# A change to a kernel

A Trainium2 kernel in raw Bass. Each change is traced through the code before it is run; then its result is given, and at the end why.

## The inputs

From the reference program:

~~~python
kernel_name = 'mk_xattn_ffn_d4_seqx_r8_c1eb67'
~~~

The reference program's inputs, by name, type and shape:

~~~text
x: float32 [4, 256, 256]
ctx_2048: float32 [4, 1601, 256]
pos_BxS2: int32 [4, 1601]
itok_BxS_4096_4607: int32 [4, 256]
L0_xattn_W_qkv: float32 [768, 256]
L0_xattn_W_o: float32 [256, 256]
L0_xattn_beta_q: float32 []
L0_xattn_beta_k: float32 []
L0_xattn_gate: float32 []
L0_xattn_log_tau: float32 []
L0_ffn_W1: float32 [8, 256, 512]
L0_ffn_b1: float32 [8, 512]
L0_ffn_W2: float32 [8, 512, 512]
L0_ffn_b2: float32 [8, 512]
L0_ffn_W3: float32 [8, 512, 256]
L0_ffn_b3: float32 [8, 256]
L0_ffn_Wg: float32 [256, 8]
L0_ffn_bg: float32 [8]
L1_xattn_Wq: float32 [2048, 256]
L1_xattn_Wk: float32 [512, 256]
L1_xattn_Wv: float32 [512, 256]
L1_xattn_Wo: float32 [256, 2048]
L1_xattn_q_norm_w: float32 [128]
L1_xattn_k_norm_w: float32 [128]
L1_ffn_weight: float32 [256, 256]
L1_ffn_scale_weight: float32 [256]
L1_ffn_bias: float32 [256]
L2_xattn_q_w: float32 [256, 256]
L2_xattn_q_b: float32 [256]
L2_xattn_k_w: float32 [256, 256]
L2_xattn_k_b: float32 [256]
L2_xattn_v_w: float32 [256, 256]
L2_xattn_v_b: float32 [256]
L2_xattn_k_img_w: float32 [256, 256]
L2_xattn_k_img_b: float32 [256]
L2_xattn_v_img_w: float32 [256, 256]
L2_xattn_v_img_b: float32 [256]
L2_xattn_o_w: float32 [256, 256]
L2_xattn_o_b: float32 [256]
L2_xattn_norm_q_w: float32 [256]
L2_xattn_norm_k_w: float32 [256]
L2_xattn_norm_k_img_w: float32 [256]
L2_ffn_Wg: float32 [256, 8]
L2_ffn_W1: float32 [8, 256, 352]
L2_ffn_W3: float32 [8, 256, 352]
L2_ffn_W2: float32 [8, 352, 256]
L2_ffn_sw1: float32 [256, 352]
L2_ffn_sw3: float32 [256, 352]
L2_ffn_sw2: float32 [352, 256]
L3_xattn_Wq: float32 [256, 2048]
L3_xattn_Wk: float32 [256, 512]
L3_xattn_Wv: float32 [256, 512]
L3_xattn_Wo: float32 [2048, 256]
L3_xattn_q_norm_w: float32 [128]
L3_xattn_k_norm_w: float32 [128]
L3_ffn_w_gate: float32 [256, 8]
L3_ffn_w_gate_up: float32 [8, 256, 256]
L3_ffn_w_down: float32 [8, 128, 256]
L3_ffn_w_sh_gate_up: float32 [256, 1024]
L3_ffn_w_sh_down: float32 [512, 256]
~~~

## The kernel

This version passes the check below. Parts that the changes do not touch are left out, as marked.

~~~python
from contextlib import ExitStack
import concourse.bass as bass
import numpy as np
from concourse import mybir
from concourse.alu_op_type import AluOpType as ALU
F32 = mybir.dt.float32
F32R = mybir.dt.float32r
I32 = mybir.dt.int32
U32 = mybir.dt.uint32
ACT = mybir.ActivationFunctionType
AX = mybir.AxisListType
P = 128
B, S, D = 4, 256, 256
CTX = 1601
CTXP = CTX + 1
DC = D // P
QT = S // P
TT = B * QT
CTILES = -(-CTX // P)
CLAST = CTX - (CTILES - 1) * P
TOPK_CTX = 54
# ... lines 22 to 24 left out
class Step:
    def __init__(self, eng, sem):
        self.eng, self.sem, self.n = eng, sem, 0
    def __call__(self, ins):
        self.n += 1
        ins.then_inc(self.sem, 1)
        self.eng.wait_ge(self.sem, self.n)
class Stage:
# ... lines 33 to 39 left out
    def sb(self, name, shape, dt=F32):
        return self.ctx.enter_context(self.nc.sbuf_tensor(f"{self.name}_{name}", shape, dt))
    def sem(self, name):
        s = self.ctx.enter_context(self.nc.semaphore(f"{self.name}_{name}"))
        self.sems.append(s)
        return s
# ... lines 46 to 52 left out
def make_constants(nc, m, load_first, load_weights):
    with Stage(nc, "const") as st:
        made = st.sem("made")
# ... lines 56 to 76 left out
def norm_block(nc, st, m, x_sb, zt_hi, zt_lo, tiles, x_src, sems, scratch, extra_loads=(), name="norm"):
# ... lines 78 to 82 left out
    with nc.Block(name=name) as block:
# ... lines 84 to 92 left out
        def _(dve):
            step = Step(dve, dstep)
# ... lines 95 to 135 left out
def memory_attention(nc, m, w):
    CH = [(a, min(a + 512, CTXP)) for a in range(0, CTXP, 512)]
    ROUNDS = -(-TOPK_CTX // 8)
    AT = (TOPK_CTX - 1) % 8
    TURN = [(c, t0, min(t0 + 4, CTILES)) for t0 in range(0, CTILES, 4) for c in range(DC)]
    NT = len(TURN)
    PT = [(t0, min(t0 + 4, CTILES)) for t0 in range(0, CTILES, 4)]
    FULL = (CTILES - 1) * P
    ITEMS = ([("CX", 0), ("CX", 1), ("NX", 0), ("CX", 2), ("CX", 3)] + [("Q", o) for o in range(DC)]
# ... lines 145 to 150 stand in the diff
        stats, mv, rstd, z = (st.sb("stats", [P, QT, 6]), st.sb("mv", [P, QT, 2]), st.sb("rstd", [P, 2, QT]),
                              st.sb("z", [P, QT, D]))
        rows = [st.sb(f"rows{i}", [P, CTILES, D]) for i in range(3)]
        wf = st.sb("wf", [P, 2, DC * D])
        wr = [st.sb(f"wr{i}", [P, 2, DC * D], F32R) for i in range(2)]
        minus_r = st.sb("minus_r", [P, P], F32R)
        knob = st.sb("knob", [P, 12])
        qt = [st.sb(f"qt{i}", [P, DC, S], F32R) for i in range(2)]
# ... lines 159 to 165 stand in the diff
        ot = [st.sb(f"ot{i}", [P, DC, S], F32R) for i in range(2)]
        wq_in, wo_in, knobs_in, x_in, xs_in, ct_out = [st.sem(n) for n in "wq_in wo_in knobs_in x_in xs_in ct_out".split()]
        rows_in = [st.sem(f"rows_in{i}") for i in range(B)]
# ... lines 169 to 176 stand in the diff
        coef = knob[:, 11:12]
        def number(b, task):
            return b * NI + ITEMS.index(task)
        def ring(i):
            return 4 if i < NI else 2
        def bank(i):
            return m.ps[:, 4 + i % ring(i), :]
        def parts(task):
            kind, k = task
            if kind == "CX":
                c, t0, t1 = TURN[k]
                a, e = t0 * P, min(t1 * P, CTX)
# ... lines 189 to 192 left out
        def load_first(sp):
# ... lines 194 to 198 left out
            sp.dma_start(rows[0][0:CLAST, CTILES - 1, :], w["ctx"][0, FULL:CTX, :]).then_inc(rows_in[0], 16)
# ... lines 200 to 206 left out
        with nc.Block(name="a0_all") as block:
            @block.sync
            def _(sp):
                def load_rows(b):
# ... lines 211 to 214 left out
                    sp.dma_start(rows[b % 3][0:CLAST, CTILES - 1, :], w["ctx"][b, FULL:CTX, :])\
                      .then_inc(rows_in[b], 16)
                def store(b):
                    sp.wait_ge(item_free, number(b, ("CX", NT - 1)) + 1)
# ... lines 219 to 229 left out
                sp.wait_ge(ct_out, 32 * B)
            @block.tensor
            def _(pe):
                def turn(b, task):
                    kind, k = task
                    i = number(b, task)
                    if i >= ring(i):
                        pe.wait_ge(item_free, i - ring(i) + 1)
# ... lines 238 to 258 left out
                    else:
                        pe.wait_ge(w_lo, 1)
                        pe.wait_ge(item_free, number(b, ("NX", 0)) + 1)
# ... lines 262 to 267 left out
                    ins.then_inc(item_ready, 1)
                def rest(b, task):
                    i = number(b, task)
                    (hi, _lo), width = parts(task)
                    if i == NI:
# ... lines 273 to 276 left out
                    pe.wait_ge(item_hi, i + 1)
                    pe.matmul(bank(i)[:, 0:width], minus_r[:, :], hi, start=False, stop=True, skip_group_check=True)\
                      .then_inc(item_rest, 1)
                def items(b):
                    for j, task in enumerate(ITEMS):
                        if b >= 2 and j == LATE:
                            project(b - 2, 1)
                        turn(b, task)
                        if b and j:
                            rest(b, ITEMS[j - 1])
                    if b:
                        rest(b, ITEMS[-1])
                def scores(b, q):
                    if QT * b + q:
                        pe.wait_ge(raw_ok, QT * b + q)
                    elif b == 0:
                        pe.wait_ge(zeroed, 2)
                    for k, (a, e) in enumerate(CH):
                        n = 0
                        if q == 0:
                            pe.wait_ge(item_free, max(number(b, ("Q", DC - 1)), number(b, ("CX", DC * (k + 1) - 1))) + 1)
                        for c in range(DC):
                            for s, v in HALVES:
                                ins = pe.matmul(m.ps[:, k, 0:e - a], qt[s][:, c, q * P:(q + 1) * P],
                                                ct[v][:, c, a:e], start=(n == 0), stop=(n == 3 * DC - 1))
                                n += 1
# ... lines 303 to 309 stand in the diff
                        elif j:
                            pe.wait_ge((o_lo, y_done)[k], j)
                        for t in range(t0, t1):
                            r = P if t < CTILES - 1 else CLAST
                            ins = pe.transpose(m.ps[0:r, 6 + k % 2, (t - t0) * P:(t - t0 + 1) * P],
                                               expd[:, q, t * P:t * P + r], m.ident[:, :])
# ... lines 316 to 334 left out
                items(0)
                scores(0, 0)
                scores(0, 1)
                for b in range(B):
                    if b + 1 < B:
                        items(b + 1)
# ... lines 341 to 344 left out
                    if b + 1 < B:
                        scores(b + 1, 0)
                    project(b, 0)
                    if b + 1 < B:
# ... lines 349 to 351 left out
                project(B - 1, 1)
            @block.scalar
            def _(act):
                def high(b, task):
                    i = number(b, task)
                    (hi, _lo), width = parts(task)
                    act.wait_ge(item_ready, i + 1)
                    if task == ("CX", 0) and b:
                        act.wait_ge(ct_out, 32 * b)
                    act.activation(hi, bank(i)[:, 0:width], ACT.Copy).then_inc(item_hi, 1)
                def low(b, task):
                    i = number(b, task)
# ... lines 364 to 371 stand in the diff
                    if b:
                        low(b, ITEMS[-1])
                def keep(b, q):
# ... lines 375 to 388 stand in the diff
                        r = P if t1 < CTILES else CLAST
                        act.wait_ge(pt_turned, j * len(PT) + k + 1)
                        act.activation(pt[0:r, t0:t1, q * P:(q + 1) * P],
                                       m.ps[0:r, 6 + k % 2, 0:(t1 - t0) * P]
# ... lines 393 to 399 left out
                act.activation(knob[:, 4:5], knob[:, GATE:GATE + 1], ACT.Exp, scale=-1.0).then_inc(kact, 1)
                act.activation(knob[:, 5:6], knob[:, TAU:TAU + 1], ACT.Exp).then_inc(kact, 1)
                act.wait_ge(wq_in, 16)
                act.wait_ge(coef_ok, 1)
                act.activation(wf[:, 0, :], wf[:, 0, :], ACT.Copy, scale=coef).then_inc(w_scaled, 1)
                act.wait_ge(w_scaled, 1)
                act.activation(wr[0][:, 0, :], wf[:, 0, :], ACT.Copy).then_inc(w_hi, 1)
                items(0)
# ... lines 408 to 420 stand in the diff
                    if b + 1 < B:
                        keep(b + 1, 0)
                        keep(b + 1, 1)
                    take_weights(b, 1)
                    take_output(b, 1)
            @block.gpsimd
# ... lines 427 to 436 stand in the diff
                def row_stats(b):
                    for q in range(QT):
                        ins = dve.bn_stats(stats[:, q, :], m.x[:, QT * b + q, :])
                    step(ins)
# ... lines 441 to 444 left out
                def normalise(b):
                    dve.wait_ge(rstd_ok, b + 1)
                    if b:
                        dve.wait_ge(item_ready, number(b - 1, ("NX", 0)) + 1)
                    for q in range(QT):
# ... lines 450 to 472 stand in the diff
                                      m.ps[:, 6, 0:D].rearrange("p (c n) -> p c n", c=DC),
                                      ot[0][:, :, q * P:(q + 1) * P].bitcast(F32), ALU.subtract)\
# ... lines 475 to 480 stand in the diff
                def first_low(task):
                    i = number(0, task)
                    (hi, lo), width = parts(task)
                    dve.wait_ge(item_hi, i + 1)
                    dve.tensor_tensor(lo, bank(i)[:, 0:width], hi.bitcast(F32), ALU.subtract).then_inc(item_free, 1)
# ... lines 486 to 493 left out
                step(dve.reciprocal(knob[:, 7:8], knob[:, 6:7]))
# ... lines 495 to 506 left out
                for b in range(B):
                    for r in range(ROUNDS):
                        largest(b, 0, r)
                        if r == 0 and b + 1 < B:
# ... lines 511 to 527 stand in the diff
KVH, REP = 4, 4
VW = HD + 1
GROUP_TURNS = {
    True: (
        "PR0 N0 R0 PX0", "Q0 R1 Q1", "RA0", "R2 QN0 KV0 KV1", "NZ0 R3 KV2 OX0 QR0", "OX1 QR1 KV3 QN1 QR2",
# ... lines 533 to 554 left out
GROUPS = B * KVH
# ... lines 556 to 582 left out
def grouped_attention(nc, m, name, w, rope):
    tiles = [(t * P, P if t < CTILES - 1 else CLAST, None) for t in range(CTILES)]
    if rope:
        tiles += [(CTX + q * P, P, q) for q in range(QT)]
    KT = len(tiles)
    NK = CTX + (S if rope else 0)
# ... lines 589 to 592 left out
    JG = NJ // NG
# ... lines 594 to 599 left out
    with Stage(nc, name) as st:
# ... lines 601 to 626 left out
        rsum = st.sb("rsum", [P, JG])
# ... lines 628 to 639 left out
        norm_in, zeroed = st.sem("norm_in"), st.sem("zeroed")
        ct_in = [st.sem(f"ct_in{i}") for i in range(2)]
        pos_in, rows_ok, angles, tab_ok = [st.sem(n) for n in "pos_in rows_ok angles tab_ok".split()]
        (x_in, pre0, pre1, pre2, stored, w_hi, w_lo, dstep, pstep, var_ok, nrstd_ok, z_ok,
         item_ready, item_act, item_free, k_scaled, q_scaled, k_ready, q_normed, r_ready, neg_done, diag_done,
         st_ready, exp_done, seeded, pv_done, o_done, x_done, x_copied) = [st.sem(n) for n in (
             "x_in pre0 pre1 pre2 stored w_hi w_lo dstep pstep var_ok nrstd_ok z_ok "
             "item_ready item_act item_free k_scaled q_scaled k_ready q_normed r_ready neg_done diag_done "
             "st_ready exp_done seeded pv_done o_done x_done x_copied").split()]
        pre = (pre0, pre1, pre2)
        def run(label, turns, attend):
            flat = [task for turn in turns for task in turn]
            items = [t for t in flat if t[0] in ("PX", "NX", "KV", "Q", "KX", "QX", "OX", "Y", "NB")]
            number = {task: i for i, task in enumerate(items)}
            acted = {task: i + 1 for i, task in enumerate(t for t in items if t[0] not in ("PX", "Y", "NB"))}
# ... lines 655 to 681 left out
            with nc.Block(name=label) as block:
                @block.sync
                def _(sp):
                    def load_positions(b):
# ... lines 686 to 688 left out
                        sp.dma_start(pos_i[CTILES - 1:CTILES, 0:CLAST],
                                     w["pos"][b:b + 1, full:CTX]).then_inc(pos_in, 16)
# ... lines 691 to 732 left out
                    def XC(g, _i):
                        b = g // KVH + 1
                        if b < B:
# ... lines 736 to 739 left out
                    def KV(g, t):
                        if g % KVH == KVH - 2 and t == CTILES - 1 and g + KVH < GROUPS:
                            sp.wait_ge(item_ready, number[("KV", g, t)] + 1)
                            load_context(g // KVH + 1, 0)
                            load_context(g // KVH + 1, 1)
                    def PR(g, _i):
                        b = g // KVH + 2
                        if b < B:
# ... lines 748 to 758 left out
                    sp.wait_ge(stored, 16 * (B - 1))
                @block.tensor
                def _(pe):
                    def begin(task):
                        i = number[task]
                        if i >= len(ITEM_BANKS):
                            pe.wait_ge(item_free, i - len(ITEM_BANKS) + 1)
                        return m.ps[:, bank(task), :]
                    def PX(g, _i):
                        out = begin(("PX", g, 0))
                        pe.wait_ge(rows_ok, turn_of_batch(g))
                        pe.transpose(out[:, 0:KT], pos_rows[:, :], m.ident[0:KT, 0:KT]).then_inc(item_ready, 1)
                    def NX(g, i):
# ... lines 772 to 777 left out
                        ins.then_inc(item_ready, 1)
                    def KV(g, t):
# ... lines 780 to 794 left out
                        ins.then_inc(item_ready, 1)
                    def Q(g, q):
# ... lines 797 to 799 left out
                        if g in norms and q == 0:
                            pe.wait_ge(item_free, number[norms[g]] + 1)
# ... lines 802 to 808 left out
                        ins.then_inc(item_ready, 1)
                    def KX(g, k):
# ... lines 811 to 817 left out
                        ins.then_inc(item_ready, 1)
                    def QX(g, k):
# ... lines 820 to 825 left out
                        ins.then_inc(item_ready, 1)
                    def OX(g, k):
# ... lines 828 to 831 left out
                        ins.then_inc(item_ready, 1)
                    def Y(g, q):
# ... lines 834 to 836 left out
                        pe.wait_ge(item_free, number[("OX", g, 1)] + 1)
# ... lines 838 to 845 left out
                        ins.then_inc(item_ready, 1)
                    def R(g, r):
# ... lines 848 to 851 left out
                        if r == 8:
                            pe.wait_ge(item_free, number[("KX", g, len(KB) - 1)] + 1)
# ... lines 854 to 859 left out
                    def NB(g, G):
                        out = begin(("NB", g, G))
                        pe.wait_ge(diag_done, diags[("R", g, 7 if G else 15)])
                        pe.matmul(out, m.ones_r[:, :],
                                  diag[:, G * JG:(G + 1) * JG, :].rearrange("p j n -> p (j n)"),
                                  start=True, stop=True).then_inc(item_ready, 1)
# ... lines 866 to 909 left out
                def _(act):
                    def W(g, k):
                        if loaded(g, k):
                            act.wait_ge(pre[k], 16 * loaded(g, k))
                        if k == 2 and ("Y", g, 1) in number:
                            act.wait_ge(item_ready, number[("Y", g, 1)] + 1)
                        act.activation(wr[k][0][:, :], wf[k][:, :], ACT.Copy).then_inc(w_hi, 1)
                    def begin(task):
                        act.wait_ge(item_ready, number[task] + 1)
# ... lines 919 to 921 left out
                    def KV(g, t):
# ... lines 923 to 927 left out
                        act.activation(square[0:r, i % 4, :], src[0:r, 0:HD], ACT.Square,
                                       accum_out=k_sq[0:r, 0, t:t + 1])
                        act.activation(v_rows[(g + 1) % 2][0:r, t, 0:HD], src[0:r, HD:2 * HD], ACT.Copy)\
                           .then_inc(item_act, 1)
                    def Q(g, q):
# ... lines 933 to 937 left out
                        for h in range(REP):
                            i = q * REP + h
                            ins = act.activation(square[:, 4 + h, :], src[:, h * HD:(h + 1) * HD],
                                                 ACT.Square, accum_out=q_sq[:, 0, i:i + 1])
# ... lines 942 to 952 left out
                    def exp(n):
                        r = tiles[n % KT][1]
                        act.wait_ge(st_ready, n + 1)
                        if n >= 3:
                            act.wait_ge(pv_done, n - 2)
                        act.activation(probs[0:r, n % 3, :], m.ps[0:r, 4 + n % 2, :], ACT.Exp)\
                           .then_inc(exp_done, 1)
                    def seed(n):
                        G, t = divmod(n % T, KT)
                        r = tiles[t][1]
                        if t == 0:
                            act.wait_ge(item_free, number[("NB", n // T if G else n // T - 1, G)] + 1)
# ... lines 965 to 973 left out
                    for n, turn in enumerate(turns):
                        if attend:
                            exp(n)
# ... lines 977 to 982 left out
                def _(pool):
                    step = Step(pool, pstep)
# ... lines 985 to 988 left out
                    def KN(g, c):
# ... lines 990 to 994 left out
                        pool.wait_ge(item_free, number[("KV", g, t1 - 1)] + 1)
# ... lines 996 to 998 left out
                    def QN(g, q):
                        if q == 0:
# ... lines 1001 to 1005 left out
                            pool.wait_ge(item_free, number[("Q", g, QT - 1)] + 1)
# ... lines 1007 to 1009 left out
                    def R(g, r):
# ... lines 1011 to 1014 left out
                        if r in (1, 9) and ("NB", g - 1, 1 if r == 1 else 0) in number:
                            pool.wait_ge(item_ready, number[("NB", g - 1, 1 if r == 1 else 0)] + 1)
# ... lines 1017 to 1040 left out
                def _(dve):
                    step = Step(dve, dstep)
# ... lines 1043 to 1046 left out
                    def begin(task):
                        if task in acted:
                            dve.wait_ge(item_act, acted[task])
                        else:
                            dve.wait_ge(item_ready, number[task] + 1)
                        return m.ps[:, bank(task), :]
                    def low(task, dst, hi, width):
                        src = begin(task)
                        dve.tensor_tensor(dst, src[:, 0:width], hi.bitcast(F32), ALU.subtract)\
                           .then_inc(item_free, 1)
# ... lines 1057 to 1074 left out
                    def KV(g, t):
                        r = tiles[t][1]
                        src = begin(("KV", g, t))
                        dve.tensor_tensor(k_rows[0:r, t, :], src[0:r, 0:HD], kw[0:r, :], ALU.mult)\
                           .then_inc(item_free, 1)
                    def Q(g, q):
                        src = begin(("Q", g, q))
                        dve.tensor_tensor(q_rows[:, q, :, :], src.rearrange("p (h n) -> p h n", h=REP),
                                          qw[:, :].unsqueeze(1).to_broadcast([P, REP, HD]), ALU.mult)\
                           .then_inc(item_free, 1)
# ... lines 1085 to 1128 left out
                    def Y(g, q):
                        src = begin(("Y", g, q))
                        dve.tensor_tensor(x_b[:, q, :], x_b[:, q, :], src[:, 0:D], ALU.add).then_inc(item_free, 1)
                        if g % KVH == 0:
                            dve.wait_ge(item_free, number[("Y", g, q)] + 1)
# ... lines 1134 to 1155 left out
                    def NB(g, G):
# ... lines 1157 to 1159 left out
                        dve.tensor_copy(negb[:, G, :], begin(("NB", g, G))).then_inc(item_free, 1)
                    def outputs(k):
# ... lines 1162 to 1164 left out
                        step(dve.reciprocal(rsum[:, :].unsqueeze(2), o[:, :, HD:VW]))
                        if G == 0 and g:
                            dve.wait_ge(item_free, number[("OX", g, 1)] + 1)
                        dve.tensor_tensor(o_rows[:, G * JG:(G + 1) * JG, :], o[:, :, 0:HD],
                                          rsum[:, :].unsqueeze(2).to_broadcast([P, JG, HD]), ALU.mult)\
# ... lines 1170 to 1178 left out
                    def PX(g, _i):
                        src = begin(("PX", g, 0))
                        step(dve.tensor_copy(pos_f[:, :], src[:, 0:KT]))
                        dve.engine_nop().then_inc(item_free, 1)
# ... lines 1183 to 1224 left out
        with nc.Block(name=f"{name}_last") as block:
            @block.sync
            def _(sp):
                sp.wait_ge(x_done, QT)
                sp.dma_start(m.x[:, (B - 1) * QT:B * QT, :], x_b[:, :, :]).then_inc(stored, 16)
                sp.wait_ge(stored, 16)
            @block.tensor
            def _(pe):
                for k in range(2):
                    for i in range(4):
                        ins = pe.transpose(m.ps[:, 2 + k, i * P:(i + 1) * P], o_rows[:, 4 * k + i, :], m.ident[:, :])
                    ins.then_inc(item_ready, 1)
                pe.wait_ge(item_free, 2)
                for q in range(QT):
# ... lines 1239 to 1246 left out
                    ins.then_inc(item_ready, 1)
            @block.scalar
            def _(act):
                for k in range(2):
                    act.wait_ge(item_ready, k + 1)
                    act.activation(ot[0][:, k * 512:(k + 1) * 512], m.ps[:, 2 + k, :], ACT.Copy).then_inc(item_act, 1)
            @block.vector
            def _(dve):
                for k in range(2):
                    dve.wait_ge(item_act, k + 1)
                    dve.tensor_tensor(ot[1][:, k * 512:(k + 1) * 512], m.ps[:, 2 + k, :],
                                      ot[0][:, k * 512:(k + 1) * 512].bitcast(F32), ALU.subtract).then_inc(item_free, 1)
                for q in range(QT):
                    dve.wait_ge(item_ready, 2 + q + 1)
# ... lines 1261 to 1263 left out
TOK = B * S
# ... lines 1265 to 1269 left out
class FfnBase:
    def __init__(self, st, m):
# ... lines 1272 to 1275 left out
        self.nsem = [st.sem("n_" + n) for n in NORM_SEMS]
    def norm(self, nc, st, m, extra=()):
# ... lines 1278 to 1280 left out
class Gates:
    def __init__(self, st):
        self.wg_f = st.sb("wg_f", [P, DC, NE])
        self.wg = [st.sb(f"wg{i}", [P, DC, NE], F32R) for i in range(2)]
        self.bias = st.sb("gate_bias", [P, NE])
# ... lines 1286 to 1294 left out
def gelu_experts(nc, m, w):
    H = 512
    HC = H // P
    NB, BS = SLOT_BLOCKS, SLOT_BLOCK
# ... lines 1299 to 1306 left out
    with Stage(nc, "f0") as st:
# ... lines 1308 to 1327 left out
        after = st.sb("after", [P, NB, NE])
# ... lines 1329 to 1336 left out
        made, dstep, gate_in, var_ok, rstd_ok, z_ok, z_turned, zt_ok, z_hi, z_lo = [
            st.sem(n) for n in "made dstep gate_in var_ok rstd_ok z_ok z_turned zt_ok z_hi z_lo".split()]
        logits, shifted, exped, hot_ok, const_ok, upto_ok, counted, ranked, of_ok, slot_ok, hot_slots_ok = [
            st.sem(n) for n in ("logits shifted exped hot_ok const_ok upto_ok counted ranked of_ok slot_ok "
                                "hot_slots_ok").split()]
        w_in, sent = m.w_in, m.sent
        z_in = [st.sem(f"z_in{i}") for i in range(2)]
        y_out = [st.sem(f"y_out{i}") for i in range(2)]
        w_hi, w_hi2, w_lo, t_ready, zt_hi, zt_lo, h_ready, hi_done, lo_done, full_done, y_ready, y_done = [
            st.sem(n) for n in ("w_hi w_hi2 w_lo t_ready zt_hi zt_lo h_ready hi_done lo_done full_done y_ready "
                                "y_done").split()]
# ... lines 1348 to 1351 left out
        with nc.Block(name="f0_all") as block:
            @block.gpsimd
            def _(pool):
                def fetch_weights(b):
                    if b >= 3:
                        pool.wait_ge(w_lo, split_no(b - 3, 3))
                        pool.wait_ge(hi_done, U * (b - 2))
                        pool.wait_ge(y_done, BQ * (b - 2))
# ... lines 1360 to 1382 left out
                pool.affine_select(out=upper[:, :], in_=upper[:, :], compare_op=ALU.is_ge, fill=-1.0, base=0,
# ... lines 1384 to 1400 left out
            def _(sp):
# ... lines 1402 to 1407 left out
                sp.dma_start(gates.bias[:, :], w["bg"].partition_broadcast(P)).then_inc(gate_in, 16)
# ... lines 1409 to 1411 left out
                for b in range(NB):
                    if b and b + 2 < NB:
                        load_rows(b + 2)
                    sp.wait_ge(y_done, BQ * (b + 1))
# ... lines 1416 to 1420 left out
            def _(pe):
# ... lines 1422 to 1472 left out
                def third(b):
                    pe.wait_ge(w_lo, split_no(b, 3))
                    for q in range(BQ):
                        if b:
                            pe.wait_ge(y_done, BQ * (b - 1) + q + 1)
# ... lines 1478 to 1518 left out
            def _(act):
                def split(b, part):
                    act.wait_ge(w_in[b % 3], 16 * (b // 3 + 1))
                    if b and part == 0:
                        act.wait_ge(h_ready, U * (b - 1) + HC)
                    elif b and part < 3:
                        act.wait_ge(h_ready, U * b)
                    elif b:
                        act.wait_ge(y_ready, BQ * b)
                    act.activation(wr[0][:, cuts[part]:cuts[part + 1]], wf[:, b % 3, cuts[part]:cuts[part + 1]], ACT.Copy)\
                       .then_inc(w_hi2 if part == 2 else w_hi, 1)
# ... lines 1530 to 1532 left out
                def unit(b, l, o):
# ... lines 1534 to 1537 left out
                    bias = wf[:, b % 3, B12 + HC * l + o:B12 + HC * l + o + 1]
                    act.activation(full[:, u % 3, :], m.ps[:, u % 4, 0:BS], ACT.Gelu, bias=bias).then_inc(full_done, 1)
                    act.activation(h[l][0][:, o, :], m.ps[:, u % 4, 0:BS], ACT.Gelu, bias=bias).then_inc(hi_done, 1)
# ... lines 1541 to 1546 left out
                act.activation(gates.prob[:, :, :], gates.logit[:, :, :], ACT.Exp).then_inc(exped, 1)
# ... lines 1548 to 1571 left out
            def _(dve):
                step = Step(dve, dstep)
# ... lines 1574 to 1588 left out
                def split(b, part):
                    if part == 2:
                        dve.wait_ge(w_hi2, b + 1)
                    else:
                        dve.wait_ge(w_hi, 3 * b + min(part, 2) + 1)
                    cols = slice(cuts[part], cuts[part + 1])
                    dve.tensor_tensor(wr[1][:, cols], wf[:, b % 3, cols], wr[0][:, cols].bitcast(F32), ALU.subtract)\
                       .then_inc(w_lo, 1)
# ... lines 1597 to 1606 left out
                def output(b, q):
# ... lines 1608 to 1610 left out
                    dve.tensor_tensor(yb[:, b % 2, q, :], m.ps[:, 4 + q, 0:D], wf[:, b % 3, B3:B3 + D], ALU.add)\
                       .then_inc(y_done, 1)
# ... lines 1613 to 1631 left out
                step(dve.tensor_tensor(gates.logit[:, :, :], m.ps[:, 4, 0:TT * NE].rearrange("p (t e) -> p t e", e=NE),
                                       gates.bias[:, :].unsqueeze(1).to_broadcast([P, TT, NE]), ALU.add))
# ... lines 1634 to 1638 left out
                step(dve.reciprocal(gates.row[:, 1, :], gates.row[:, 0, :]))
# ... lines 1640 to 1643 left out
                for t in range(TT):
                    ins = dve.max_index(out=gates.index[:, t, :], in_max=gates.top[:, t, :],
                                        in_values=gates.prob[:, t, :])
# ... lines 1647 to 1669 left out
                step(dve.tensor_tensor(after[:, :, :], block_f[:, :].unsqueeze(2).to_broadcast([P, NB, NE]),
                                       by_expert(ends, NB), ALU.is_ge))
# ... lines 1672 to 1717 left out
def scaled_linear(nc, m, w):
    with Stage(nc, "f1") as st:
# ... lines 1720 to 1723 left out
        bias = st.sb("bias", [P, D])
        w_full, w_hi, w_lo, y_ready, y_done, dstep = [
            st.sem(n) for n in ("w_full", "w_hi", "w_lo", "y_ready", "y_done", "dstep")]
        f.norm(nc, st, m, [(flat2(wf[:, :, :]), w["w"]), (scale[:, :], w["scale"].partition_broadcast(P)),
                           (bias[:, :], w["bias"].partition_broadcast(P))])
        with nc.Block(name="f1_linear") as block:
            @block.vector
            def _(dve):
# ... lines 1732 to 1736 left out
                step = Step(dve, dstep)
                step(dve.tensor_tensor(f.x[:, :, :], f.x[:, :, :],
                                       bias[:, :].unsqueeze(1).to_broadcast([P, TT, D]), ALU.add))
                for t in range(TT):
                    dve.wait_ge(y_ready, t + 1)
                    dve.tensor_tensor(f.x[:, t, :], f.x[:, t, :], m.ps[:, t, 0:D], ALU.add).then_inc(y_done, 1)
# ... lines 1743 to 1758 left out
def silu_experts(nc, m, w, out):
# ... lines 1760 to 1763 left out
    with Stage(nc, "f3") as st:
# ... lines 1765 to 1774 left out
        arrived = [st.sem(f"w_in{i}") for i in range(3)]
        wg_in, dstep, var_ok, rstd_ok, z_ok, turned, zt_hi, zt_lo, wg_split, iota_ok = [
            st.sem(n) for n in "wg_in dstep var_ok rstd_ok z_ok turned zt_hi zt_lo wg_split iota_ok".split()]
        logits, taken, shifted, exped, w_hi, w_lo, gu_ready, silu_done, full_done, h_hi, h_lo, y_ready, y_done, moved = [
            st.sem(n) for n in ("logits taken shifted exped w_hi w_lo gu_ready silu_done full_done h_hi h_lo y_ready "
# ... lines 1780 to 1788 left out
        with nc.Block(name="f3_all") as block:
            @block.sync
            def _(sp):
# ... lines 1792 to 1800 left out
                for t in range(0, TT, 2):
                    sp.wait_ge(y_done, TT * NE + t + 2)
# ... lines 1803 to 1805 left out
            def _(pe):
# ... lines 1807 to 1839 left out
                def down(u, hf):
# ... lines 1841 to 1843 left out
                    for t in range(hf * HT, (hf + 1) * HT):
                        if u >= SHARED:
                            pe.wait_ge(y_done, outputs_before(u, t))
# ... lines 1847 to 1865 left out
            def _(act):
# ... lines 1867 to 1870 left out
                def split(u):
                    act.wait_ge(arrived[u % 3], 16 * (u // 3 + 1))
                    if u >= 3:
                        act.wait_ge(gu_ready, 2 * u - 1)
                    act.activation(wr[0][:, u % 3, :], wf[:, u % 3, :], ACT.Copy).then_inc(w_hi, 1)
# ... lines 1876 to 1891 left out
                for i in range(2 * N):
# ... lines 1893 to 1897 left out
                    if i == 1:
                        act.wait_ge(shifted, 1)
                        act.activation(gates.prob[:, :, :], gates.logit[:, :, :], ACT.Exp).then_inc(exped, 1)
# ... lines 1901 to 1903 left out
                def split(u):
                    pool.wait_ge(w_hi, u + 1)
                    pool.tensor_tensor(wr[1][:, u % 3, :], wf[:, u % 3, :], wr[0][:, u % 3, :].bitcast(F32),
                                       ALU.subtract).then_inc(w_lo, 1)
# ... lines 1908 to 1924 left out
            def _(dve):
# ... lines 1926 to 1986 left out
                def outputs(u, hf):
                    for t in range(hf * HT, (hf + 1) * HT):
                        dve.wait_ge(y_ready, TT * (u - SHARED + 1) + (t | 1) + 1)
                        if u >= SHARED:
                            dve.wait_ge(y_done, TT * (u - SHARED) + t + 1)
# ... lines 1992 to 1996 left out
                        ins.then_inc(y_done, 1)
# ... lines 1998 to 2019 left out
def capacity_experts(nc, m, w):
# ... lines 2021 to 2023 left out
    HC = len(SIZES)
# ... lines 2025 to 2028 left out
    with Stage(nc, "f2") as st:
# ... lines 2030 to 2055 left out
        arrived = [st.sem(f"w_in{i}") for i in range(N)]
        expert_in = [st.sem(f"expert_in{i}") for i in range(EPB)]
        wg_in, dstep, var_ok, rstd_ok, z_ok, turned, zt_hi, zt_lo, wg_split, made, const_ok = [
            st.sem(n) for n in "wg_in dstep var_ok rstd_ok z_ok turned zt_hi zt_lo wg_split made const_ok".split()]
        logits, taken, shifted, exped, w_hi, w_lo, gu_ready, silu_done, full_done, h_hi, h_lo, y_ready, y_done = [
            st.sem(n) for n in ("logits taken shifted exped w_hi w_lo gu_ready silu_done full_done h_hi h_lo y_ready "
                                "y_done").split()]
        zr_hi, zr_lo, first_ok, ranked, flat_ok, fb_ready, fb_ok, hot_ok, sent, xd_ok = [
            st.sem(n) for n in "zr_hi zr_lo first_ok ranked flat_ok fb_ready fb_ok hot_ok sent xd_ok".split()]
        e_gate, e_up, e_silu, hid_ok, oe_ready, oe_hi, oe_lo, dt_ok, dt_used, c_ready, c_done = [
            st.sem(n) for n in "e_gate e_up e_silu hid_ok oe_ready oe_hi oe_lo dt_ok dt_used c_ready c_done".split()]
# ... lines 2067 to 2072 left out
        with nc.Block(name="f2_all") as block:
# ... lines 2074 to 2090 left out
            def _(pe):
# ... lines 2092 to 2124 left out
                def down(u, hf):
                    r = SIZES[u]
                    pe.wait_ge(h_lo, 2 * u + hf + 1)
                    for t in range(hf * HT, (hf + 1) * HT):
                        if u * TT + t >= 2:
                            pe.wait_ge(y_done, u * TT + t - 1)
# ... lines 2131 to 2182 left out
                def send_back(e):
                    if e == 0:
                        pe.wait_ge(fb_ok, 1)
                        pe.wait_ge(y_done, N * TT)
# ... lines 2187 to 2233 left out
                def split(u):
                    act.wait_ge(arrived[u], 16)
                    act.activation(wr[0][:, u, :], wf[:, u, :], ACT.Copy).then_inc(w_hi, 1)
# ... lines 2237 to 2287 left out
                def split(u):
                    pool.wait_ge(w_hi, u + 1)
                    pool.tensor_tensor(wr[1][:, u, :], wf[:, u, :], wr[0][:, u, :].bitcast(F32), ALU.subtract)\
                        .then_inc(w_lo, 1)
# ... lines 2292 to 2527 left out
def image_text_attention(nc, m, w):
# ... lines 2529 to 2536 left out
    KT = len(tiles)
# ... lines 2538 to 2558 left out
    with Stage(nc, "a2") as st:
# ... lines 2560 to 2585 left out
        small_in, ct_in, zeroed, w_hi, w_lo, dstep, pstep = [
# ... lines 2587 to 2597 left out
        ox_ready, o_taken, rows_ok, or_ready, or_hi, or_lo, y_ready, y_done, xb_done = [
# ... lines 2599 to 2622 left out
        with nc.Block(name="a2_all") as block:
# ... lines 2624 to 2791 left out
            def _(act):
# ... lines 2793 to 2798 left out
                def SQ(b, t):
# ... lines 2800 to 2808 left out
                    act.activation(square[0:r, n % 2, :], k_rows[0:r, t, :], ACT.Square,
                                   accum_out=sq[0:r, 0, t:t + 1]).then_inc(sq_done, 1)
                def QQ(b, q):
# ... lines 2812 to 2817 left out
                    act.activation(square[:, 2 + q, :], q_rows[:, q, :], ACT.Square,
                                   accum_out=sq[:, 0, KT + q:KT + q + 1]).then_inc(qq_done, 1)
# ... lines 2820 to 2885 left out
            def _(pool):
# ... lines 2887 to 2891 left out
                def inverse(a, e):
                    step(pool.tensor_scalar(sq[:, 1, a:e], sq[:, 0, a:e], 1.0 / D, 1e-6, ALU.mult, ALU.add))
                    return pool.tensor_tensor(sq[:, 2, a:e], sq[:, 1, a:e], m.nhalf[:, 0:1].to_broadcast([P, e - a]),
                                              ALU.pow)
# ... lines 2896 to 3183 left out
~~~

## The check

Each version is built for the chip and then run in the instruction-level simulator with its race detector on. The run must end, and the outputs must be finite and agree with the reference within bounds. A version can fail by a data race, a semaphore race, a deadlock, NaN or inf, wrong values, a read of memory that it has not written, or a refusal by the build. The simulator fills memory that was never written with NaN and refuses most reads of bytes that still belong to an earlier tile.

## Change 1, to the kernel above

~~~diff
--- before.py
+++ after.py
@@ -145,6 +145,7 @@
              + [("CX", k) for k in range(4, NT)])
     NI = len(ITEMS)
     LATE = 5
+    EXP_AT = 6
     with Stage(nc, "a0") as st:
         zt = [st.sb(f"zt{i}", [P, DC, S], F32R) for i in range(2)]
         ct = [st.sb(f"ct{i}", [P, DC, CTXP], F32R) for i in range(2)]
@@ -159,7 +160,8 @@
         negm = st.sb("negm", [P, QT])
         raw = [st.sb(f"raw{i}", [P, QT, CTX]) for i in range(2)]
         work = st.sb("work", [P, CTX])
-        best = st.sb("best", [P, 8])
+        best = st.sb("best", [P, 2, 8])
+        kept = st.sb("kept", [P, CTX])
         expd = st.sb("expd", [P, QT, CTX])
         rsum = st.sb("rsum", [P, 2, QT])
         pt = st.sb("pt", [P, CTILES, S])
@@ -169,8 +171,9 @@
         first_rows = [st.sem(f"first_rows{i}") for i in range(len(PT) - 1)]
         w_scaled, w_hi, w_lo, kact, dstep, zeroed, coef_ok, var_ok, rstd_ok, z_ok = [
             st.sem(n) for n in "w_scaled w_hi w_lo kact dstep zeroed coef_ok var_ok rstd_ok z_ok".split()]
-        item_ready, item_hi, item_rest, item_free, s_ready, raw_ok, neg_ok, exp_ok, mask_ok = [
-            st.sem(n) for n in "item_ready item_hi item_rest item_free s_ready raw_ok neg_ok exp_ok mask_ok".split()]
+        item_ready, item_hi, item_rest, item_free, s_ready, raw_ok, neg_ok, exp_ok, top_ok = [
+            st.sem(n) for n in "item_ready item_hi item_rest item_free s_ready raw_ok neg_ok exp_ok top_ok".split()]
+        pstep, kept_ok, inv_ok = [st.sem(n) for n in "pstep kept_ok inv_ok".split()]
         minus_ok, pt_turned, pt_ok, o_ready, o_hi, o_lo, y_ready, y_done = [
             st.sem(n) for n in "minus_ok pt_turned pt_ok o_ready o_hi o_lo y_ready y_done".split()]
         GATE, TAU, BQ, BK = range(4)
@@ -303,7 +306,7 @@
                     ins.then_inc(s_ready, 1)
                 def turn_weights(b, q):
                     j = QT * b + q
-                    pe.wait_ge(mask_ok, j + 1)
+                    pe.wait_ge(exp_ok, j + 1)
                     for k, (t0, t1) in enumerate(PT):
                         if k >= 2:
                             pe.wait_ge(pt_ok, j * len(PT) + k - 1)
@@ -364,8 +367,10 @@
                     (_hi, lo), width = parts(task)
                     act.wait_ge(item_rest, i - NI + 1)
                     act.activation(lo, bank(i)[:, 0:width], ACT.Copy).then_inc(item_free, 1)
-                def items(b):
+                def items(b, exp_of=None):
                     for j, task in enumerate(ITEMS):
+                        if j == EXP_AT and b:
+                            exp(exp_of, 0)
                         high(b, task)
                         if b and j:
                             low(b, ITEMS[j - 1])
@@ -375,14 +380,17 @@
                     j = QT * b + q
                     act.wait_ge(s_ready, j + 1)
                     if b >= 2:
-                        act.wait_ge(mask_ok, j - 2 * QT + 1)
+                        act.wait_ge(kept_ok, j - 2 * QT + 1)
                     act.activation(raw[b % 2][:, q, :], flat2(m.ps[:, 0:4, :])[:, 0:CTX], ACT.Copy).then_inc(raw_ok, 1)
                 def exp(b, q):
                     j = QT * b + q
                     act.wait_ge(neg_ok, j + 1)
+                    act.wait_ge(kept_ok, j + 1)
                     if b:
                         act.wait_ge(pt_turned, (j - QT + 1) * len(PT))
-                    act.activation(expd[:, q, :], raw[b % 2][:, q, :], ACT.Exp, bias=negm[:, q:q + 1]).then_inc(exp_ok, 1)
+                        act.wait_ge(inv_ok, j - QT + 1)
+                    act.activation(expd[:, q, :], kept[:, :], ACT.Exp, bias=negm[:, q:q + 1],
+                                   accum_out=rsum[:, 0, q:q + 1]).then_inc(exp_ok, 1)
                 def take_weights(b, q):
                     j = QT * b + q
                     for k, (t0, t1) in enumerate(PT):
@@ -408,13 +416,12 @@
                 act.wait_ge(wo_in, 16)
                 act.activation(wr[0][:, 1, :], wf[:, 1, :], ACT.Copy).then_inc(w_hi, 1)
                 keep(0, 0)
-                exp(0, 0)
                 keep(0, 1)
                 for b in range(B):
-                    if b:
+                    if b + 1 < B:
+                        items(b + 1, b)
+                    else:
                         exp(b, 0)
-                    if b + 1 < B:
-                        items(b + 1)
                     take_weights(b, 0)
                     take_output(b, 0)
                     exp(b, 1)
@@ -427,10 +434,21 @@
             def _(pool):
                 for i in range(2):
                     pool.memset(ct[i][:, :, CTX:CTXP].bitcast(F32), 0.0).then_inc(zeroed, 1)
+                step = Step(pool, pstep)
+                def keep_largest(b, q):
+                    j = QT * b + q
+                    pool.wait_ge(top_ok, j + 1)
+                    if j:
+                        pool.wait_ge(exp_ok, j)
+                    step(pool.tensor_scalar(kept[:, :], raw[b % 2][:, q, :], best[:, j % 2, AT:AT + 1], -3.0e38,
+                                            ALU.is_lt, ALU.mult))
+                    pool.tensor_tensor(kept[:, :], kept[:, :], raw[b % 2][:, q, :], ALU.add).then_inc(kept_ok, 1)
                 for b in range(B):
                     pool.wait_ge(var_ok, b + 1)
                     pool.tensor_tensor(rstd[:, 1, :], rstd[:, 0, :], m.nhalf[:, 0:1].to_broadcast([P, QT]),
                                        ALU.pow).then_inc(rstd_ok, 1)
+                    for q in range(QT):
+                        keep_largest(b, q)
             @block.vector
             def _(dve):
                 step = Step(dve, dstep)
@@ -450,23 +468,28 @@
                         dve.tensor_scalar(z[:, q, :], m.x[:, QT * b + q, :], mv[:, q, 0:1], rstd[:, 1, q:q + 1],
                                           ALU.subtract, ALU.mult).then_inc(z_ok, 1)
                 def largest(b, q, r):
+                    j = QT * b + q
                     left = raw[b % 2][:, q, :] if r == 0 else work[:, :]
+                    eight = best[:, j % 2, :]
                     if r == 0:
-                        dve.wait_ge(raw_ok, QT * b + q + 1)
-                    step(dve.max(out=best[:, :], in_=left))
+                        dve.wait_ge(raw_ok, j + 1)
+                        if j >= 2:
+                            dve.wait_ge(kept_ok, j - 1)
+                    if r == ROUNDS - 1:
+                        dve.max(out=eight, in_=left).then_inc(top_ok, 1)
+                        return
+                    step(dve.max(out=eight, in_=left))
                     if r == 0:
-                        if b or q:
-                            dve.wait_ge(exp_ok, QT * b + q)
-                        dve.tensor_scalar(negm[:, q:q + 1], best[:, 0:1], -1.0, None, ALU.mult).then_inc(neg_ok, 1)
-                    if r < ROUNDS - 1:
-                        step(dve.match_replace(out=work[:, :], in_to_replace=best[:, :], in_values=left,
-                                               imm_value=-3.0e38))
-                def mask(b, q):
-                    dve.wait_ge(exp_ok, QT * b + q + 1)
-                    step(dve.scalar_tensor_tensor(out=expd[:, q, :], in0=raw[b % 2][:, q, :],
-                                                  scalar=best[:, AT:AT + 1], in1=expd[:, q, :],
-                                                  op0=ALU.is_ge, op1=ALU.mult, accum_out=rsum[:, 0, q:q + 1]))
-                    dve.reciprocal(rsum[:, 1, q:q + 1], rsum[:, 0, q:q + 1]).then_inc(mask_ok, 1)
+                        if j >= 2:
+                            dve.wait_ge(exp_ok, j - 1)
+                        dve.tensor_scalar(negm[:, q:q + 1], eight[:, 0:1], -1.0, None, ALU.mult).then_inc(neg_ok, 1)
+                    step(dve.match_replace(out=work[:, :], in_to_replace=eight, in_values=left, imm_value=-3.0e38))
+                def inverse(b, q):
+                    j = QT * b + q
+                    dve.wait_ge(exp_ok, j + 1)
+                    if b:
+                        dve.wait_ge(y_done, j - QT + 1)
+                    dve.reciprocal(rsum[:, 1, q:q + 1], rsum[:, 0, q:q + 1]).then_inc(inv_ok, 1)
                 def output_low(b, q):
                     dve.wait_ge(o_hi, QT * b + q + 1)
                     dve.tensor_tensor(ot[1][:, :, q * P:(q + 1) * P],
@@ -475,6 +498,7 @@
                        .then_inc(o_lo, 1)
                 def add_output(b, q):
                     dve.wait_ge(y_ready, QT * b + q + 1)
+                    dve.wait_ge(inv_ok, QT * b + q + 1)
                     dve.scalar_tensor_tensor(out=m.x[:, QT * b + q, :], in0=m.ps[:, 7, 0:D],
                                              scalar=rsum[:, 1, q:q + 1], in1=m.x[:, QT * b + q, :], op0=ALU.mult,
                                              op1=ALU.add).then_inc(y_done, 1)
@@ -511,17 +535,18 @@
                             row_stats(b + 1)
                         if r == 1 and b + 1 < B:
                             normalise(b + 1)
-                        if r == 3 and b:
+                        if r == 4 and b:
+                            inverse(b - 1, 1)
                             output_low(b - 1, 1)
-                        if r == 4 and b:
+                        if r == 5 and b:
                             add_output(b - 1, 1)
-                    mask(b, 0)
                     for r in range(ROUNDS):
                         largest(b, 1, r)
-                        if r == 5:
-                            output_low(b, 0)
+                        if r == 3:
+                            inverse(b, 0)
+                    output_low(b, 0)
                     add_output(b, 0)
-                    mask(b, 1)
+                inverse(B - 1, 1)
                 output_low(B - 1, 1)
                 add_output(B - 1, 1)
 HD = 128
~~~

### Trace

1. Hunks in order.
 - `EXP_AT = 6` is a position in the Activation queue's item loop.
 - `best` becomes `[P, 2, 8]`, and `kept` `[P, CTX]` is new.
 - `mask_ok` goes, and `top_ok`, `pstep`, `kept_ok`, `inv_ok` come.
 - PE `turn_weights` waits `exp_ok` instead of `mask_ok`.
 - Activation `items(b, exp_of)` issues `exp(exp_of, 0)` at j = 6, and `keep` waits `kept_ok`.
 - `exp` reads `kept`, writes `expd` and accumulates into `rsum[:, 0, q]`.
 - The early `exp(0, 0)` before the Activation main loop goes, and the loop passes b to `items(b + 1, b)`.
 - GpSimd gets `keep_largest(b, q)` twice inside its `rstd` loop.
 - Vector `largest` uses two slots of `best` and raises `top_ok` on the last round; `mask` becomes `inverse`.
 - `add_output` waits `inv_ok`, and the Vector calls move between rounds.

2. Arithmetic of the new mask. For raw below the threshold, `is_lt` gives 1, times -3.0e38 gives -3.0e38, and adding raw leaves about -3.0e38. Otherwise it gives a signed zero plus raw, which is raw. After the bias, the exp of -3.0e38 is 0. Could an overflow appear? Scores of ordinary size cannot push -3.0e38 past -3.4e38. The complement of the old `is_ge` is exact, so ties behave as before. `accum_out` sums the same kept weights.

3. Legality. The GpSimd operands `kept`, `raw` and `best` all come from `st.sb`, so no PSUM is touched. The threshold is a `[P, 1]` fp32 column. The form with two scalars and two ops is used on GpSimd elsewhere (`inverse` in the a2 stage), where both are immediates. `kept` adds 6404 bytes per partition and `best` 32. The SBUF total with the `m` tensors cannot be formed from the printed lines.

4. Buffers of `keep_largest`. For j = 0 it waits `top_ok` 1. For j = 1 it waits `top_ok` 2 and `exp_ok` 1, so `exp(0, 0)` has finished reading `kept`. The first GpSimd instruction is followed by `step`, so its write is complete before the in-place add. `exp(b, q)` waits `kept_ok, j + 1`. Each access to `kept` is therefore ordered with the next.

5. `best` slots. j = 2 writes slot 0 after `kept_ok, j - 1` = 1, which means the GpSimd reads for j = 0 are complete. j = 7 waits 6, which covers j = 5. The last round's `dve.max` carries `top_ok` without a step; the next Vector instruction that writes `work` is in round 0 of the following j, behind a step on that round's max. That step waits only for the counted `dstep` instruction. With Vector execution in queue order and completion of the later max awaited, the earlier read of `work` is over, because the Vector queue is strict FIFO. The simulator's race detector on this pair is a minor doubt, closed also for j ≥ 2 by `kept_ok`, which follows `top_ok`, but only for j - 2.

6. `raw` reuse. `keep(2, 0)` has j = 4 and waits `kept_ok` 1, so the GpSimd read of j = 0 is complete. That read waited for `top_ok` 1, after all Vector rounds of j = 0. `keep(3, 1)` has j = 7 and waits 4, which covers j = 3. No reader of `raw` is left outstanding.

7. `rsum` and `expd`. `exp(1, 0)` has j = 2 and waits `pt_turned` for all of j = 0 and `inv_ok` 1, so `rsum[:, 0, 0]` has been read. `inverse` for j = 2 waits `y_done` 1 before overwriting `rsum[:, 1, 0]`. `add_output` waits `inv_ok`. `negm` for j = 2 is overwritten after `exp_ok` 1. These hold.

8. Now progress, starting with Vector at b = 0. `ROUNDS` = ceil(54 / 8) = 7, so r runs 0 to 6. `top_ok` is raised only under `if r == ROUNDS - 1:`, at r = 6. Before that, r = 0 runs `row_stats(1)`, and r = 1 runs `largest(0, 0, 1)` and then `normalise(1)`.

9. `normalise(b)` opens with `dve.wait_ge(rstd_ok, b + 1)`. With argument 1 that is `rstd_ok` ≥ 2. Who supplies the second increment? The GpSimd loop does, through `.then_inc(rstd_ok, 1)`, once per trip. The printed GpSimd block is whole, and its `rstd_ok` increments number B = 4, which match the highest wait `b + 1` = 4.

10. GpSimd by hand. Trip b = 0: wait `var_ok` 1, compute `rstd`, `rstd_ok` becomes 1. Then `for q in range(QT): keep_largest(b, q)` begins with q = 0, which opens with `pool.wait_ge(top_ok, j + 1)`, that is `top_ok` ≥ 1. Trip b = 1, which would make `rstd_ok` 2, stands behind both `keep_largest(0, 0)` and `keep_largest(0, 1)` on the same queue. The second of these also needs `top_ok` 2 and `exp_ok` 1.

11. Does the circle close? Vector is held at r = 1 of (0, 0) by `rstd_ok` ≥ 2. `top_ok` 1 comes at r = 6 of the same loop, further down the Vector queue. GpSimd is held by `top_ok` ≥ 1 with `rstd_ok` at 1. Neither wait has another source: `top_ok` is incremented only in `largest`. A queue executes its waits in program order, so neither engine can pass the other. The former GpSimd loop held only `var_ok` waits between `rstd` computations, so it could reach trip 1 as soon as `row_stats(1)` was done. The new calls remove that freedom.

12. The rest of the machine at that point. PE `items(1)` reaches `("NX", 0)`, which needs the normalised rows of batch 1, and those never come. Activation stops in `items(1, 0)` on the matching `item_ready`, before its j = 6 `exp(0, 0)`. The placement of `EXP_AT` is therefore a second dependence on `normalise(1)`: even `exp_ok` 1 stands behind batch 1's norm item, so `keep_largest(0, 1)` could not run before trip 1 either.

13. Weighing. Buffer reuse, mask values and legality show no certain fault, and the small doubt of step 5 lies later or is covered by queue order. The wait circle between `normalise(1)` on Vector and `keep_largest(0, 0)` on GpSimd depends on no timing and is met in the first batch on every schedule. The forecast is that the run stops with Vector waiting on `rstd_ok` 2 and GpSimd on `top_ok` 1.

Verdict before the run: it deadlocks (chance of passing: 2 in 100).

### Result

The version deadlocked.

~~~text
DeadlockException: Deadlock detected!
simulate(): machine quiescent with 25 timeline(s) still parked — deadlock:
  core 0 I-1142: parked on SemWait { wait: SyncWait { sync_type: semaphore, id: 133, ant_name: Some("a0_item_ready"), wait_mode: sem_ge_imm, wait_value: Some(14), wait_reg: None }, receive_overhead_ns: 8 }
  core 0 I-115: parked on SemWait { wait: SyncWait { sync_type: semaphore, id: 136, ant_name: Some("a0_item_free"), wait_mode: sem_ge_imm, wait_value: Some(22), wait_reg: None }, receive_overhead_ns: 0 }
  core 0 I-1408: parked on SemWait { wait: SyncWait { sync_type: semaphore, id: 141, ant_name: Some("a0_top_ok"), wait_mode: sem_ge_imm, wait_value: Some(1), wait_reg: None }, receive_overhead_ns: 35 }
[cut]
~~~

## Trying a fix

Steps 9 to 11 found this circle: `a0_top_ok` 1 is GpSimd's wait there, and `a0_item_ready` 14 is the consequence in step 12; Vector's line lies in the cut part. GpSimd must supply batch b's `rstd_ok` before either `keep_largest` of batch b - 1.

~~~diff
--- before.py
+++ after.py
@@ -448,6 +448,9 @@
                     pool.tensor_tensor(rstd[:, 1, :], rstd[:, 0, :], m.nhalf[:, 0:1].to_broadcast([P, QT]),
                                        ALU.pow).then_inc(rstd_ok, 1)
-                    for q in range(QT):
-                        keep_largest(b, q)
+                    if b:
+                        for q in range(QT):
+                            keep_largest(b - 1, q)
+                for q in range(QT):
+                    keep_largest(B - 1, q)
             @block.vector
             def _(dve):
~~~

`rstd_ok` 2 now needs only `var_ok` 2 from round 0, so Vector reaches `top_ok` 1. In later batches the preceding `keep_largest` needs only an already reachable `exp_ok`. `EXP_AT` 6 follows `LATE` 5, so `project` can release Vector's round 5 first. Increment counts stay the same. Remaining risks are orders in left-out PE lines and a first full run of the new mask; both look small. Chance of passing: 88 in 100.

The patched version passed the check.

The run confirms that the circle is gone and that the rest of change 1 passes; the patched version was not run on a chip. The patch cures the fault and gives up no part of the change.

The forecast's "needs only an already reachable `exp_ok`" is false: `keep_largest` also waits `top_ok`, for the pair 0, 1 at count 2, which Vector reaches before `normalise(2)`. That `project` releases round 5 guesses at left-out PE lines, and that `var_ok` 2 comes from round 0 rests on the left-out end of `row_stats`.

## Why change 1 failed

The rule comes from the code: each queue meets its waits in order, and `rstd_ok` and `top_ok` have one source each, so the producer of one may not stand behind a wait that its consumer can satisfy only after it has received that value.

Before the change the GpSimd loop held only `var_ok` waits, and Vector raises that count before it needs the matching `rstd_ok`. A chip would hang too, because the circle needs no particular timing (not run).

The trace in hindsight. The forecast was right, and steps 8 to 11 decided it. The PE and `z` lines on which step 12 rests are partly left out.

Step 5 says the doubt is "closed also for j ≥ 2 by `kept_ok`", but `kept_ok` does not close it, as the step's own ending "but only for j - 2" half admits: the wait for the value j - 1 covers index j - 2, while the last reader of `work` is index j - 1. The step's queue argument and its wait on round 0's max remain.

The first result settles the circle. The patched version keeps the `work`, `kept`, `raw` and `rsum` lines, so the check accepts those accesses.

To carry over. When a wait is added to a queue that raises another signal further on, as on the next trip of its loop, check whether the awaited signal needs that later one first, directly or through other engines.
